# A change to a kernel

A Trainium2 kernel in Tile for eight cores. Each change is traced through the code before it is run; then its result is given, and at the end why.

## The inputs

From the reference program:

~~~python
kernel_name = 'mk_adj_ffn_d1_adj_r2_e09bed'
~~~

The reference program's inputs, by name, type and shape, before any split over the cores:

~~~text
x: bfloat16 [128, 128, 256]
adj: bfloat16 [128, 128]
L0_gnn_Wq: bfloat16 [256, 256]
L0_gnn_bq: bfloat16 [256]
L0_gnn_Wk: bfloat16 [256, 256]
L0_gnn_bk: bfloat16 [256]
L0_gnn_Wv: bfloat16 [256, 256]
L0_gnn_bv: bfloat16 [256]
L0_gnn_Wo: bfloat16 [256, 256]
L0_gnn_bo: bfloat16 [256]
L0_ffn_Wg: bfloat16 [256, 8]
L0_ffn_bg: bfloat16 [8]
L0_ffn_W1: bfloat16 [8, 256, 384]
L0_ffn_b1: bfloat16 [8, 384]
L0_ffn_W2: bfloat16 [8, 384, 256]
L0_ffn_b2: bfloat16 [8, 256]
~~~

## The kernel

This version passes the check below. Parts that the changes do not touch are left out, as marked.

~~~python
import numpy as np
import concourse.bass as bass
from concourse import mybir
from concourse.replica_groups import get_cc_xor_peer_info
BF = mybir.dt.bfloat16
HF = mybir.dt.float16
F32 = mybir.dt.float32
I32 = mybir.dt.int32
U32 = mybir.dt.uint32
ALU = mybir.AluOpType
AF = mybir.ActivationFunctionType
AX = mybir.AxisListType
NB, D, NE, HID = 16, 256, 8, 384
SCALE = float(1.0 / np.sqrt(32.0))
DEN_SCALE = 2.0 ** -14
SEGS = [(0, 10), (10, 16)]
NSEG = len(SEGS)
CAPS = [(b - a) * 128 for a, b in SEGS]
BS = 128
W = D + 4
BIG = 1 << 20
NBLKS = [(2 * 128 * (b - a) - NE) // BS + NE for a, b in SEGS]
NBLK = max(NBLKS)
SEG_OF = [s for s, (a, b) in enumerate(SEGS) for _ in range(a, b)]
CHUNKS = [[(t, t + 2) for t in range(a, b, 2)] for a, b in SEGS]
CHUNK_OF = [(t - t % 2, t - t % 2 + 2) for t in range(NB)]
CLAMPED = "every table entry is clamped on the vector engine to the range given here"
FLAGGED = "the flag is 128 less a sum of 128 zeros and ones"
ROWS = [NE * c + 256 for c in CAPS]
def input_shard_spec():
    return {"x": (("core_a", "core_b", "hbm"), None, None)}
def kernel(tc, ins, outs):
# ... lines 33 to 36 left out
    with contextlib.ExitStack() as st:
        st.enter_context(nc.allow_low_precision(reason="integer-valued indices and counts"))
        cst = st.enter_context(tc.sbuf_pool(name="cst", bufs=1))
        wk = st.enter_context(tc.sbuf_pool(name="wk", bufs=2))
        fk = st.enter_context(tc.sbuf_pool(name="fk", bufs=3))
        ast = st.enter_context(contextlib.ExitStack())
        pa = ast.enter_context(tc.psum_pool(name="pa", bufs=1))
        pn = pa.tile([128, 512], F32, name="pn")
        pxp = pa.tile([128, 2, D], F32, name="pxp")
        ptp = pa.tile([128, 512], HF, name="ptp")
        prr = pn[:, 320:512]
        ast2 = st.enter_context(contextlib.ExitStack())
        pas = ast2.enter_context(tc.psum_pool(name="pas", bufs=1))
        pq = pas.tile([128, 512], F32, name="pq")
        psc = [pas.tile([128, 2, 2, 128], F32, name=f"psc{r}") for r in range(4)]
        x_sb = cst.tile([128, NB, D], BF, name="x_sb")
        wq = cst.tile([128, 2, D], BF, name="wq")
        wkk = cst.tile([128, 2, D], BF, name="wkk")
        wv = cst.tile([128, 2, D], BF, name="wv")
        wo = cst.tile([128, 2, D], BF, name="wo")
        wg = cst.tile([128, 2, NE], BF, name="wg")
        w1 = cst.tile([128, NE * 2 * HID], BF, name="w1")
        w2 = cst.tile([128, NE * 3 * D], BF, name="w2")
        adj = cst.tile([128, 128], BF, name="adj")
        brow = cst.tile([8, 128], BF, name="brow")
        b1r = cst.tile([NE, HID], BF, name="b1r")
        bo_row = cst.tile([1, D], BF, name="bo_row")
        bg_row = cst.tile([128, NE], BF, name="bg_row")
# ... lines 65 to 82 left out
        b2all = cst.tile([128, NE * D], BF, name="b2all")
        zt = cst.tile([128, 2 * W], HF, name="zt")
        nc.vector.memset(zt[:].bitcast(F32), 0.0)
        ztv = zt[:].bitcast(I32).rearrange("p (a w) -> p a w", a=2)
        xn2a = cst.tile([128, NB, W], HF, name="xn2a")
        xn2i = xn2a[:].bitcast(I32)
        xg = [nc.dram_tensor(f"xg{s}", (ROWS[s], W), HF) for s in range(NSEG)]
        yg = [nc.dram_tensor(f"yg{s}", (2 * CAPS[s], D), HF) for s in range(NSEG)]
        def clear(s):
            k = ROWS[s] // 256
            for k0 in range(0, k, 8):
                k1 = min(k, k0 + 8)
                nc.sync.dma_start(out=xg[s][256 * k0:256 * k1, :].rearrange("(k p a) d -> p k (a d)", p=128, a=2),
                                  in_=zt[:].unsqueeze(1).to_broadcast([128, k1 - k0, 2 * W]))
        def late_loads(dep):
            nc.gpsimd.tensor_copy(w1[:, 0:1], dep)
            nc.gpsimd.tensor_copy(w2[:, 0:1], dep)
            nc.gpsimd.tensor_copy(b2all[:, 0:1], dep)
            index_columns()
            clear(0)
            nc.sync.dma_start(out=w1[:].rearrange("p (e c n) -> p e c n", e=NE, c=2), in_=g("ffn_W1").rearrange("e (c p) n -> p e c n", p=128))
            nc.sync.dma_start(out=w2[:].rearrange("p (e c n) -> p e c n", e=NE, c=3), in_=g("ffn_W2").rearrange("e (c p) n -> p e c n", p=128))
            nc.sync.dma_start(out=b2all[:], in_=g("ffn_b2").rearrange("(o e) n -> o (e n)", o=1).to_broadcast([128, NE * D]))
            clear(1)
        idh = cst.tile([128, 128], HF, name="idh")
        idb = cst.tile([128, 128], BF, name="idb")
# ... lines 109 to 112 left out
        mhalf = cst.tile([128, 4], F32, name="mhalf")
        nc.gpsimd.memset(mhalf[:], -0.5)
        row1 = cst.tile([128, 128], HF, name="row1")
        nc.gpsimd.memset(row1[:], 0.0)
        nc.gpsimd.memset(row1[0:1, :], 1.0)
        bo_f = cst.tile([128, D], HF, name="bo_f")
        nc.gpsimd.memset(bo_f[:], 0.0)
        mb = cst.tile([128, 128], BF, name="mb")
        big = 1e9 / SCALE
        nc.vector.tensor_scalar(out=mb[:], in0=adj[:], scalar1=big, scalar2=-big, op0=ALU.mult, op1=ALU.add)
        ones_h = cst.tile([128, 128], HF, name="ones_h")
        nc.gpsimd.memset(ones_h[:], 1.0)
        tri = cst.tile([128, 128], HF, name="tri")
        nc.gpsimd.affine_select(out=tri[:], in_=ones_h[:], pattern=[[1, 128]], compare_op=ALU.is_gt,
                                fill=0.0, base=0, channel_multiplier=-1)
        iota_e = cst.tile([128, NE], F32, name="iota_e")
        iota_i = cst.tile([128, 64], I32, name="iota_i")
        nc.gpsimd.iota(iota_i[:, 0:NE], pattern=[[1, NE]], base=0, channel_multiplier=0)
        nc.vector.tensor_copy(iota_e[:], iota_i[:, 0:NE])
        iota_b = cst.tile([128, NBLK], F32, name="iota_b")
        nc.gpsimd.iota(iota_i[:, 8:8 + NBLK], pattern=[[1, NBLK]], base=0, channel_multiplier=0)
        nc.vector.tensor_copy(iota_b[:], iota_i[:, 8:8 + NBLK])
        iota_p = cst.tile([128, 1], F32, name="iota_p")
# ... lines 136 to 138 left out
        for sg in range(NSEG):
            ebase = cst.tile([128, NE], F32, name=f"ebase{sg}")
            nc.vector.tensor_scalar(out=ebase[:], in0=iota_e[:], scalar1=float(CAPS[sg]), scalar2=None, op0=ALU.mult)
            ebases.append(ebase)
        b256 = cst.tile([128, NBLK], F32, name="b256")
        nc.vector.tensor_scalar(out=b256[:], in0=iota_b[:], scalar1=float(BS), scalar2=None, op0=ALU.mult)
        i256 = cst.tile([128, max(CAPS) // BS], F32, name="i256")
        nc.vector.tensor_scalar(out=i256[:], in0=iota_b[:, 0:max(CAPS) // BS], scalar1=float(BS), scalar2=None, op0=ALU.mult)
        le8 = cst.tile([128, NE, NE], F32, name="le8")
        nc.vector.tensor_tensor(out=le8[:], in0=iota_e[:].unsqueeze(1).to_broadcast([128, NE, NE]),
                                in1=iota_e[:].unsqueeze(2).to_broadcast([128, NE, NE]), op=ALU.is_le)
        bT = cst.tile([128, 8], F32, name="bT")
# ... lines 151 to 153 left out
        bvT = cst.tile([128, 2], BF, name="bvT")
# ... lines 155 to 159 left out
        def index_columns():
            nc.gpsimd.memset(ztv[:, :, 0:1], BIG)
            nc.gpsimd.memset(ztv[:, :, W // 2 - 1:W // 2], BIG)
            for sg, (a, b) in enumerate(SEGS):
                for k, col in ((1, 0), (0, W // 2 - 1)):
                    nc.gpsimd.iota(xn2i[:, a:b, col:col + 1], pattern=[[128, b - a], [0, 1]], base=k * CAPS[sg], channel_multiplier=1)
        x1 = cst.tile([128, NB, D], F32, name="x1")
        oh = cst.tile([128, NB, 2, NE], HF, name="oh")
        posi = cst.tile([128, NB, 2], I32, name="posi")
        gt = cst.tile([128, NB, 2], F32, name="gt")
        mvall = cst.tile([128, NB, 2], F32, name="mvall")
        mxs = cst.tile([128, NB, 8], F32, name="mxs")
        xn = cst.tile([128, NB, D], HF, name="xn")
        v = cst.tile([128, 8, 8, 33], HF, name="v")
        nc.gpsimd.memset(v[:, :, :, 32:33], DEN_SCALE)
        def rstd(mv, n, nm):
            rs = wk.tile([128, n], F32, name="rs" + nm)
            ve = wk.tile([128, n], F32, name="ve" + nm)
            nc.vector.tensor_scalar(out=ve[:], in0=mv[:, :, 1], scalar1=1e-5, scalar2=None, op0=ALU.add)
            nc.gpsimd.tensor_tensor(out=rs[:], in0=ve[:], in1=mhalf[:, 0:n], op=ALU.pow)
            return rs
        mv1, rs1 = {}, {}
        def run(*gs):
            gs = list(gs)
            while gs:
                for x in list(gs):
                    if next(x, 0) == 0:
                        gs.remove(x)
        def seq(*gs):
            for x in gs:
                yield from x
        def ln1_stats(n):
            q, j = n // 4, n % 4
            if j == 0:
                mv1[q] = wk.tile([128, 4, 2], F32, name="mva", bufs=3)
            stt = wk.tile([128, 6], F32, name="stta", bufs=4)
            nc.vector.bn_stats(out=stt[:], in_=x_sb[:, n, :])
            yield 1
            nc.vector.bn_aggr(out=mv1[q][:, j, :], in_=stt[:])
        def ln1_fin(q):
            rs1[q] = rstd(mv1[q], 4, "a")
        def ln1_apply(q):
            for j in range(4):
                nc.vector.tensor_scalar(out=xn[:, 4 * q + j, :], in0=x_sb[:, 4 * q + j, :], scalar1=mv1[q][:, j, 0:1],
                                        scalar2=rs1[q][:, j:j + 1], op0=ALU.subtract, op1=ALU.mult)
                yield 1
        qkv = {}
        def qkv_group(q, bk=None):
            xnT = wk.tile([128, 2, 512], HF, name="xnT")
            qT = wk.tile([128, 2, 512], HF, name="qT")
            kT = wk.tile([128, 2, 512], HF, name="kT")
            qkv[q] = (qT, kT)
            bk = bk or [pq[:]] * 6
            def tr(c):
                for j in range(4):
                    nc.tensor.transpose(ptp[:, 128 * j:128 * j + 128], xn[:, 4 * q + j, 128 * c:128 * c + 128], idh[:])
                nc.vector.tensor_copy(xnT[:, c, :], ptp[:])
            def proj_qk(w, dst, b0, c):
                po = bk[b0 + c]
                for k in range(2):
                    nc.tensor.matmul(po, w[:, k, 128 * c:128 * c + 128], xnT[:, k, :], start=(k == 0), stop=(k == 1))
                nc.scalar.activation(dst[:, c, :], po, AF.Identity, bias=bT[:, b0 + c:b0 + c + 1])
            def proj_v(jj):
                po = bk[4 + jj]
                for j in range(2):
                    for k in range(2):
                        nc.tensor.matmul(po[:, D * j:D * j + D], xnT[:, k, 128 * (2 * jj + j):128 * (2 * jj + j) + 128], wv[:, k, :],
                                         start=(k == 0), stop=(k == 1))
                vs = 4 * (q % 2) + 2 * jj
                nc.scalar.copy(v[:, vs:vs + 2, :, 0:32], po.rearrange("p (j h d) -> p j h d", j=2, h=8))
# ... lines 230 to 232 left out
        def scores(u):
# ... lines 234 to 238 left out
            E_ = wk.tile([128, 4, 2, 2, 128], BF, name="E_")
# ... lines 240 to 251 left out
        def attnv_mm(u, b):
            E_ = Es[u]
            for c in range(2):
                for r in range(4):
                    h = 4 * c + r
                    nc.tensor.matmul(nm[:, h, :], E_[:, r, b, c, :], v[:, (2 * u + b) % 8, h, :], start=True, stop=True)
        def attnv_n(u, b):
            if b == 0:
                ans[u] = wk.tile([128, 2, 8, 32], HF, name="an")
            rec = wk.tile([128, 8], F32, name="rec")
            nc.vector.reciprocal(rec[:], nm[:, :, 32])
            nc.vector.scalar_tensor_tensor(out=ans[u][:, b], in0=nm[:, :, 0:32], scalar=DEN_SCALE,
                                           in1=rec[:].unsqueeze(2).to_broadcast([128, 8, 32]), op0=ALU.mult, op1=ALU.mult)
        mv2s, xn2s, rss, aTs = {}, {}, {}, {}
        tpj = ptp[:].rearrange("p (j c n) -> p j c n", j=2, c=2)
        def proj_t(u):
            an = ans[u]
            for j in range(2):
                for c in range(2):
                    nc.tensor.transpose(tpj[:, j, c, :], an[:, j, 4 * c:4 * c + 4, :].rearrange("p h d -> p (h d)"), idh[:])
        def proj_e(u):
            aT = wk.tile([128, 2, 2, 128], HF, name="aT")
            nc.vector.tensor_copy(aT[:], tpj)
            aTs[u] = aT
        def proj_x(u):
            nc.tensor.matmul(pxp[:], idb[:], x_sb[:, 2 * u:2 * u + 2, :], start=True, stop=False, skip_group_check=True)
            nc.tensor.matmul(pxp[:], row1[:], bo_f[:].unsqueeze(1).to_broadcast([128, 2, D]), start=False, stop=False, skip_group_check=True)
        def proj_o(u):
            aT = aTs.pop(u)
            for j in range(2):
                for c in range(2):
                    nc.tensor.matmul(pxp[:, j, :], aT[:, j, c, :], wo[:, c, :], start=False, stop=(j == 1 and c == 1), skip_group_check=True)
            nc.scalar.copy(x1[:, 2 * u:2 * u + 2, :], pxp[:])
        def ln2_stats(u):
            mv = mvall[:, 2 * u:2 * u + 2, :]
            mv2s[u] = mv
            stt = wk.tile([128, 2, 6], F32, name="sttb")
            for j in range(2):
                nc.vector.bn_stats(out=stt[:, j, :], in_=x1[:, 2 * u + j, :])
                yield 1
            for j in range(2):
                nc.vector.bn_aggr(out=mv[:, j, :], in_=stt[:, j, :])
                yield 1
            rss[u] = rstd(mv, 2, "b")
        def ln2_apply(u):
            mv, rs = mv2s.pop(u), rss.pop(u)
            xn2 = xn2a[:, 2 * u:2 * u + 2, 2:2 + D]
            for j in range(2):
                nc.vector.tensor_scalar(out=xn2[:, j, :], in0=x1[:, 2 * u + j, :], scalar1=mv[:, j, 0:1],
                                        scalar2=rs[:, j:j + 1], op0=ALU.subtract, op1=ALU.mult)
            xn2s[u] = xn2
        def route_t(u):
            xn2 = xn2s[u]
            tp = ptp[:].rearrange("p (c j n) -> p c j n", c=2, j=2)
            for c in range(2):
                for j in range(2):
                    nc.tensor.transpose(tp[:, c, j, :], xn2[:, j, 128 * c:128 * c + 128], idh[:])
        def route_e(u):
            xn2T = wk.tile([128, 2, 256], HF, name="xn2T")
            nc.vector.tensor_copy(xn2T[:], ptp[:].rearrange("p (c n) -> p c n", c=2))
            xn2s[u, "T"] = xn2T
        def route_r(u):
            xn2T = xn2s.pop((u, "T"))
            rp = pxp[:, 0, 0:16].rearrange("p (j e) -> p j e", j=2)
            for j in range(2):
                for c in range(2):
                    nc.tensor.matmul(rp[:, j, :], xn2T[:, c, 128 * j:128 * j + 128], wg[:, c, :],
                                     start=(c == 0), stop=(c == 1), skip_group_check=True)
        acc_prev = [None]
        As = {}
        def route_top(u):
            t = 2 * u
            rp = pxp[:, 0, 0:16].rearrange("p (j e) -> p j e", j=2)
            s = wk.tile([128, 2, NE], F32, name="s")
            nc.vector.tensor_tensor(out=s[:], in0=rp, in1=bg_row[:].unsqueeze(1).to_broadcast([128, 2, NE]), op=ALU.add)
            yield 1
            ix = wk.tile([128, 2, 8], U32, name="ix")
# ... lines 329 to 334 left out
            ixf = wk.tile([128, 2, 2], F32, name="ixf")
# ... lines 336 to 340 left out
            A = wk.tile([128, 2, NE], HF, name="A")
            nc.vector.tensor_tensor(out=A[:], in0=oh[:, t:t + 2, 0, :], in1=oh[:, t:t + 2, 1, :], op=ALU.add)
            As[u] = A
        def route_rank(u):
            t = 2 * u
            A = As.pop(u)
            rk = prr[:, 0:16].rearrange("p (j e) -> p j e", j=2)
            first = t == SEGS[SEG_OF[t]][0]
            for j in range(2):
                nc.tensor.matmul(rk[:, j, :], tri[:], A[:, j, :], start=True, stop=(first and j == 0), skip_group_check=True)
                if not first:
                    nc.tensor.matmul(rk[:, j, :], ones_h[:], acc_prev[0][:], start=False, stop=(j == 0), skip_group_check=True)
                if j == 1:
                    nc.tensor.matmul(rk[:, j, :], ones_h[:], A[:, 0, :], start=False, stop=True, skip_group_check=True)
            acc = wk.tile([128, NE], HF, name="acc", bufs=3)
            nc.vector.tensor_tensor(out=acc[:], in0=A[:, 0, :], in1=A[:, 1, :], op=ALU.add)
            if not first:
                nc.vector.tensor_tensor(out=acc[:], in0=acc[:], in1=acc_prev[0][:], op=ALU.add)
            acc_prev[0] = acc
        def route_pos(u):
            t = 2 * u
            rk = prr[:, 0:16].rearrange("p (j e) -> p j e", j=2)
            rkb = wk.tile([128, 2, NE], F32, name="rkb")
            nc.vector.tensor_tensor(out=rkb[:], in0=rk, in1=ebases[SEG_OF[t]][:].unsqueeze(1).to_broadcast([128, 2, NE]), op=ALU.add)
            yield 1
            tmp = wk.tile([128, 2, 2, NE], F32, name="tmp")
            nc.vector.tensor_tensor(out=tmp[:], in0=oh[:, t:t + 2], in1=rkb[:].unsqueeze(2).to_broadcast([128, 2, 2, NE]), op=ALU.mult)
            yield 1
            nc.vector.tensor_reduce(out=posi[:, t:t + 2, :], in_=tmp[:], axis=AX.X, op=ALU.add)
        def scatter(u, j):
            t = 2 * u
            seg = SEG_OF[t]
            for k, c0 in ((0, 2), (1, 0)):
                inst = nc.gpsimd.indirect_dma_start(
                    out=xg[seg][:, :], out_offset=bass.IndirectOffsetOnAxis(ap=posi[:, t + j, k:k + 1], axis=0),
                    in_=xn2a[:, t + j, c0:c0 + D + 2], in_offset=None, element_offset=c0)
                tc.declare_no_dep(inst.ins, group=f"sc{seg}", reason="scatters write distinct rows")
                tc.add_to_no_dep_group(f"sc{seg}", inst.ins)
        def gates(seg):
            a, b = SEGS[seg]
            TPS = b - a
            d12 = wk.tile([128, TPS], F32, name=f"d12{seg}", bufs=1)
            nc.vector.tensor_tensor(out=d12[:], in0=mxs[:, a:b, 1], in1=mxs[:, a:b, 0], op=ALU.subtract)
            ge = wk.tile([128, TPS], F32, name=f"ge{seg}", bufs=1)
            nc.scalar.activation(ge[:], d12[:], AF.Exp)
            gp = wk.tile([128, TPS], F32, name=f"gp{seg}", bufs=1)
            nc.vector.tensor_scalar(out=gp[:], in0=ge[:], scalar1=1.0, scalar2=None, op0=ALU.add)
            nc.vector.reciprocal(gt[:, a:b, 0], gp[:])
            nc.vector.tensor_tensor(out=gt[:, a:b, 1], in0=gt[:, a:b, 0], in1=ge[:], op=ALU.mult)
        def table(seg, tabs):
            cp = prr[:, 32:40]
            nc.tensor.matmul(cp, ones_h[:], acc_prev[0][:], start=True, stop=True, skip_group_check=True)
            n256, NBLK, CAP = CAPS[seg] // BS, NBLKS[seg], CAPS[seg]
            gtm = wk.tile([128, NE, n256], F32, name=f"gtm{seg}", bufs=1)
            nc.vector.tensor_tensor(out=gtm[:], in0=cp.unsqueeze(2).to_broadcast([128, NE, n256]),
                                    in1=i256[:, 0:n256].unsqueeze(1).to_broadcast([128, NE, n256]), op=ALU.is_gt)
            nbk = wk.tile([128, NE], F32, name="nbk")
            nc.vector.tensor_reduce(out=nbk[:], in_=gtm[:], axis=AX.X, op=ALU.add)
            lm = wk.tile([128, NE, NE], F32, name="lm")
            nc.vector.tensor_tensor(out=lm[:], in0=le8[:], in1=nbk[:].unsqueeze(1).to_broadcast([128, NE, NE]), op=ALU.mult)
            ends = wk.tile([128, NE], F32, name="ends")
            nc.vector.tensor_reduce(out=ends[:], in_=lm[:], axis=AX.X, op=ALU.add)
            geb = wk.tile([128, NBLK, NE], F32, name=f"geb{seg}", bufs=1)
            nc.vector.tensor_tensor(out=geb[:], in0=iota_b[:, 0:NBLK].unsqueeze(2).to_broadcast([128, NBLK, NE]),
                                    in1=ends[:].unsqueeze(1).to_broadcast([128, NBLK, NE]), op=ALU.is_ge)
            ebk = wk.tile([128, NBLK], F32, name=f"ebk{seg}", bufs=1)
            nc.vector.tensor_reduce(out=ebk[:], in_=geb[:], axis=AX.X, op=ALU.add)
            voff = wk.tile([128, NE], F32, name="voff")
            nc.vector.tensor_scalar(out=voff[:], in0=nbk[:], scalar1=-float(BS), scalar2=float(CAP), op0=ALU.mult, op1=ALU.add)
            nc.vector.tensor_tensor(out=geb[:], in0=geb[:], in1=voff[:].unsqueeze(1).to_broadcast([128, NBLK, NE]), op=ALU.mult)
            off = wk.tile([128, NBLK], F32, name=f"off{seg}", bufs=1)
            nc.vector.tensor_reduce(out=off[:], in_=geb[:], axis=AX.X, op=ALU.add)
            nc.vector.tensor_tensor(out=off[:], in0=off[:], in1=b256[:, 0:NBLK], op=ALU.add)
            tbl = wk.tile([1, 3, NBLK], I32, name=f"tbl{seg}", bufs=1)
            nc.vector.tensor_scalar(out=tbl[:, 0, :], in0=off[0:1, :], scalar1=float(NE * CAP), scalar2=None, op0=ALU.min)
            nc.vector.tensor_scalar(out=tbl[:, 1, :], in0=ebk[0:1, :], scalar1=float(NE - 1), scalar2=768.0, op0=ALU.min, op1=ALU.mult)
            nc.vector.tensor_scalar(out=tbl[:, 2, :], in0=ebk[0:1, :], scalar1=float(NE - 1), scalar2=float(D), op0=ALU.min, op1=ALU.mult)
            ohb = wk.tile([NE, NBLK], BF, name=f"ohb{seg}", bufs=1)
            nc.vector.tensor_scalar(out=ohb[:], in0=ebk[0:NE, :], scalar1=iota_p[0:NE, :], scalar2=None, op0=ALU.is_equal)
            yield 1
            bps = prr[:, 48:48 + 3 * NBLK].rearrange("p (c b) -> p c b", c=3)
            for c in range(3):
                nc.tensor.matmul(bps[:, c, :], b1r[:, 128 * c:128 * c + 128], ohb[:], start=True, stop=True, skip_group_check=True)
            yield 1
            bias = wk.tile([128, 3, NBLK], F32, name=f"bias{seg}", bufs=1)
            nc.vector.tensor_copy(bias[:], bps)
            _, offs = nc.values_load_multi_w_load_instructions(tbl[0:1, 0, :], engines=[mybir.EngineType.SP], min_val=0, max_val=NE * CAP,
                skip_runtime_bounds_check_because=CLAMPED)
            tabs.append((offs, tbl, bias))
            yield 1
            gates(seg)
        def table_regs(offs, tbl, bias, eng=mybir.EngineType.DVE):
            _, wofs = nc.values_load_multi_w_load_instructions(tbl[0:1, 1, :], engines=[mybir.EngineType.PE], min_val=0, max_val=(NE - 1) * 768,
                skip_runtime_bounds_check_because=CLAMPED)
            _, eids = nc.values_load_multi_w_load_instructions(tbl[0:1, 2, :], engines=[eng], min_val=0, max_val=(NE - 1) * D,
                skip_runtime_bounds_check_because=CLAMPED)
            return offs, wofs, eids, bias
        xTs, hTs, dis = {}, {}, {}
        xbs = {}
        def blk_ld(seg, b, offs):
            xb = fk.tile([128, W], HF, name=f"xb{seg}", bufs=8 if seg == 0 else NBLKS[1])
            nc.sync.dma_start(out=xb[:], in_=xg[seg][bass.ds(offs[b], BS), :])
            xbs[seg, b] = xb
        def blk_x(pf, tbufs, seg, b, offs, wofs, eids, bias):
            xb = xbs.pop((seg, b))
            tp = pf.tile([128, 2, 128], HF, name="tpb", bufs=tbufs)
            for c in range(2):
                nc.tensor.transpose(tp[:, c, :], xb[:, 2 + 128 * c:130 + 128 * c], idh[:])
            xT = fk.tile([128, 2, 128], HF, name="xT", bufs=5)
            nc.vector.tensor_copy(xT[:], tp[:])
            xi = xb[:].bitcast(I32)
            di = fk.tile([128, 1], I32, name="di", bufs=6)
            nc.vector.scalar_tensor_tensor(out=di[:], in0=xi[:, 0:1], scalar=float(BIG), in1=xi[:, W // 2 - 1:W // 2],
                                           op0=ALU.subtract, op1=ALU.add)
            xTs[seg, b] = xT
            dis[seg, b] = di
        def dyn(w, base, reg, n):
            return w[:, base:base + (NE - 1) * 768 + n][:, bass.ds(reg, n)]
        def blk_h(pf, hbufs, seg, b, offs, wofs, eids, bias):
            xT = xTs.pop((seg, b))
            ps = pf.tile([128, 3, 128], F32, name="ps1", bufs=hbufs)
            for c in range(3):
                for k in range(2):
                    nc.tensor.matmul(ps[:, c, :], dyn(w1, k * HID + 128 * c, wofs[b], 128), xT[:, k, :],
                                     start=(k == 0), stop=(k == 1))
            hT = fk.tile([128, 3, 128], HF, name="hT", bufs=4)
            for c in range(3):
                nc.scalar.activation(hT[:, c, :], ps[:, c, :], AF.Gelu, bias=bias[:, c, b:b + 1])
            hTs[seg, b] = hT
        def blk_y(pf, ybufs, seg, b, offs, wofs, eids, bias):
            hT = hTs.pop((seg, b))
            yp = pf.tile([128, D], F32, name="yp", bufs=ybufs)
            for c in range(3):
                nc.tensor.matmul(yp[:], hT[:, c, :], dyn(w2, c * D, wofs[b], D), start=(c == 0), stop=(c == 2 and seg == 0))
            yb = fk.tile([128, D], HF, name="yb", bufs=8)
            if seg == 0:
                nc.vector.tensor_tensor(out=yb[:], in0=yp[:], in1=b2all[:, bass.ds(eids[b], D)], op=ALU.add)
            else:
                nc.tensor.matmul(yp[:], row1[:], b2all[:, bass.ds(eids[b], D)], start=False, stop=True)
                nc.scalar.copy(yb[:], yp[:])
            inst = nc.gpsimd.indirect_dma_start(
                out=yg[seg][:, :], out_offset=bass.IndirectOffsetOnAxis(ap=dis.pop((seg, b))[:], axis=0),
                in_=yb[:], in_offset=None, bounds_check=2 * CAPS[seg] - 1, oob_is_err=False)
            tc.declare_no_dep(inst.ins, group=f"yc{seg}", reason="every token's two results are distinct rows")
            tc.add_to_no_dep_group(f"yc{seg}", inst.ins)
        def blocks(pf, bufs, seg, b0, b1, tab, lead=2):
            for i in range(b0, b1 + lead):
                if seg == 0 and i == b0:
                    for b in range(b0, min(b0 + 7, b1)):
                        blk_ld(seg, b, tab[0])
                elif seg == 0 and i + 6 < b1:
                    blk_ld(seg, i + 6, tab[0])
                if i < b1:
                    blk_x(pf, bufs[0], seg, i, *tab)
                if b0 <= i - lead + 1 < b1:
                    blk_h(pf, bufs[1], seg, i - lead + 1, *tab)
                if b0 <= i - lead < b1:
                    blk_y(pf, bufs[2], seg, i - lead, *tab)
                    yield 1
        obs = {}
        ysd = {}
        def fetch(c0, c1):
            seg = SEG_OF[c0]
            a = c0 - SEGS[seg][0]
            rows = yg[seg][:, :].rearrange("(k t p) d -> k p t d", k=2, p=128)
            ysd[c0] = []
            for k in range(2):
                y = fk.tile([128, c1 - c0, D], HF, name=f"y{k}", bufs=4)
                (nc.scalar if seg else nc.sync).dma_start(out=y[:], in_=rows[k][:, a:a + c1 - c0, :])
                ysd[c0].append(y)
        def combine(t):
            c0, c1 = CHUNK_OF[t]
            if t == c0:
                obs[c0] = x_sb[:, c0:c1, :]
            ys = ysd[c0]
            nc.vector.scalar_tensor_tensor(out=x1[:, t, :], in0=ys[0][:, t - c0, :], scalar=gt[:, t, 0:1], in1=x1[:, t, :],
                                           op0=ALU.mult, op1=ALU.add)
            nc.vector.scalar_tensor_tensor(out=obs[c0][:, t - c0, :], in0=ys[1][:, t - c0, :], scalar=gt[:, t, 1:2], in1=x1[:, t, :],
                                           op0=ALU.mult, op1=ALU.add)
            if t == c1 - 1:
                send(c0)
        def send(c0):
            dst, recv = landing[c0], sems[c0]
            for arm in tc.SwitchCoreId([mybir.EngineType.Pool]):
                rank = arm.logical % 8
                if rank:
                    peer = get_cc_xor_peer_info(arm.logical, rank, node_id_4=arm.node_id_4)
                    cc.remote_dma(dst[:, rank - 1], obs[c0], remote_sem=recv, pid=peer.peer_pid, routing_id=peer.peer_routing_id,
                                  dma_engine_mask=peer.peer_dma_mask)
                else:
                    cc.wait_entry_barrier(synchronizes=[dst[:]])
                    inc = 0
# ... lines 533 to 536 left out
        def store(c0, c1):
            for arm in tc.SwitchCoreId([mybir.EngineType.SP]):
                if arm.logical % 8 == 0:
                    for r in range(8):
                        src = landing[c0][:, r - 1] if r else obs[c0]
                        nc.sync.dma_start(out=out[16 * r + c0:16 * r + c1].rearrange("b t d -> t b d"), in_=src)
        def attention_flag():
            ok = wk.tile([128, NB], F32, name="ok", bufs=1)
            nc.vector.tensor_scalar(out=ok[:], in0=mvall[:, :, 1], scalar1=1e30, scalar2=None, op0=ALU.is_lt)
            okm = wk.tile([128, 1], HF, name="okm", bufs=1)
            nc.vector.tensor_reduce(out=okm[:], in_=ok[:], axis=AX.X, op=ALU.min)
            nc.tensor.matmul(prr[:, 160:161], ones_h[:], okm[:], start=True, stop=True, skip_group_check=True)
            fl = wk.tile([1, 1], I32, name="fl", bufs=1)
            nc.vector.tensor_scalar(out=fl[:], in0=prr[0:1, 160:161], scalar1=-1.0, scalar2=128.0, op0=ALU.mult, op1=ALU.add)
            return fl
        def exact_path():
            for sg in range(NSEG):
                clear(sg)
                n = 2 * CAPS[sg] // 256
                ztz = wk.tile([128, 2, 512], HF, name="qT")
                nc.vector.memset(ztz[:].bitcast(F32), 0.0)
                nc.sync.dma_start(out=yg[sg][:, :].rearrange("(k p a) d -> p k (a d)", p=128, a=2),
                                  in_=ztz[:, 0:1, :].to_broadcast([128, n, 512]))
            nc.vector.memset(gt[:], 0.0)
            b1T = wk.tile([128, 3, NE], F32, name="b1T", bufs=1)
            if True:
                bk = [pn, ptp, pxp]
                pt = bk[1][:, 0:256].rearrange("p (c n) -> p c n", c=2)
                ptb = bk[1][:].bitcast(BF)[:, 0:256]
                pp = bk[0][:, 0:256].rearrange("p (c n) -> p c n", c=2)
                pS = bk[0][:, 256:384]
# ... lines 568 to 570 left out
                idf = wk.tile([128, 128], F32, name="idf", bufs=1)
# ... lines 572 to 575 left out
                with tc.For_i(0, NB, 1) as i:
                    at = lambda t: t[:, bass.ds(i, 1), :].rearrange("p o d -> p (o d)")
                    xi = wk.tile([128, 2, 512], HF, name="xnT")
                    nc.vector.tensor_copy(xi[:, 0, 0:D], at(xn))
                    for c in range(2):
                        nc.tensor.transpose(pt[:, c, :], xi[:, 0, 128 * c:128 * c + 128], idh[:])
                    xT = fk.tile([128, 2, 128], HF, name="xT", bufs=5)
                    nc.vector.tensor_copy(xT[:], pt)
                    qk = []
                    for w, nm_, b0 in ((wq, "qT", 0), (wkk, "kT", 2)):
                        tf = wk.tile([128, 2, 512], HF, name=nm_)
                        f = tf[:].rearrange("p c n -> p (c n)").bitcast(F32)[:, 0:256].rearrange("p (c n) -> p c n", c=2)
                        for c in range(2):
                            for k in range(2):
                                nc.tensor.matmul(pp[:, c, :], w[:, k, 128 * c:128 * c + 128], xT[:, k, :], start=(k == 0), stop=(k == 1))
                            nc.scalar.activation(f[:, c, :], pp[:, c, :], AF.Identity, bias=bT[:, b0 + c:b0 + c + 1])
                        qk.append(f)
                    vt = wk.tile([128, 2, 8, 32], HF, name="an")
                    vf = vt[:].rearrange("p a h d -> p (a h d)").bitcast(F32)
                    for k in range(2):
                        nc.tensor.matmul(po, xT[:, k, :], wv[:, k, :], start=(k == 0), stop=(k == 1))
                    nc.vector.tensor_copy(vf, po)
                    sA = wk.tile([128, 4, 2, 2, 128], BF, name="E_")
                    sf = sA[:].rearrange("p a b c n -> p (a b c n)").bitcast(F32)
                    sB = wk.tile([128, 4, 2, 2, 128], BF, name="E_")
                    pf_ = sB[:].rearrange("p a b c n -> p (a b c n)").bitcast(F32)
                    mx = wk.tile([128, 3, 8], F32, name="mxx")
                    for h in range(8):
                        c, r = h // 4, h % 4
                        sh = sf[:, 128 * h:128 * h + 128]
                        nc.tensor.matmul(pS, qk[0][32 * r:32 * r + 32, c, :], qk[1][32 * r:32 * r + 32, c, :], start=True, stop=True)
                        nc.vector.tensor_tensor(out=sh, in0=pS, in1=mb[:], op=ALU.add)
                        nc.vector.tensor_reduce(out=mx[:, 0, h:h + 1], in_=sh, axis=AX.X, op=ALU.max)
                        nc.vector.tensor_scalar(out=sh, in0=sh, scalar1=mx[:, 0, h:h + 1], scalar2=None, op0=ALU.subtract)
                        nc.scalar.activation(sh, sh, AF.Exp, scale=SCALE)
                        nc.vector.tensor_reduce(out=mx[:, 1, h:h + 1], in_=sh, axis=AX.X, op=ALU.add)
                        nc.vector.reciprocal(mx[:, 2, h:h + 1], mx[:, 1, h:h + 1])
                        nc.vector.tensor_scalar(out=sh, in0=sh, scalar1=mx[:, 2, h:h + 1], scalar2=None, op0=ALU.mult)
                        nc.tensor.transpose(pT, sh, idf[:])
                        nc.vector.tensor_copy(pf_[:, 128 * h:128 * h + 128], pT)
                        nc.tensor.matmul(po[:, 32 * h:32 * h + 32], pf_[:, 128 * h:128 * h + 128], vf[:, 32 * h:32 * h + 32],
                                         start=True, stop=True, skip_group_check=True)
                    av = wk.tile([128, 2, 2, 128], BF, name="aT")
                    nc.vector.tensor_copy(av[:, 0].rearrange("p c n -> p (c n)"), po)
                    for c in range(2):
                        nc.tensor.transpose(ptb[:, 128 * c:128 * c + 128], av[:, 0, c, :], idb[:])
                    nc.vector.tensor_copy(av[:, 1].rearrange("p c n -> p (c n)"), ptb[:, 0:256])
                    nc.tensor.matmul(py, row1[:], bo_f[:], start=True, stop=False)
                    for c in range(2):
                        nc.tensor.matmul(py, av[:, 1, c, :], wo[:, c, :], start=False, stop=(c == 1))
                    nc.vector.tensor_tensor(out=at(x1), in0=py, in1=at(x_sb), op=ALU.add)
                    stt = wk.tile([128, 6], F32, name="stx")
                    nc.vector.bn_stats(out=stt[:], in_=at(x1))
                    mv = wk.tile([128, 1, 2], F32, name="mvx")
                    nc.vector.bn_aggr(out=mv[:, 0, :], in_=stt[:])
                    rs = rstd(mv, 1, "x")
                    xn2 = fk.tile([128, D], HF, name="yb", bufs=8)
                    nc.vector.tensor_scalar(out=xn2[:], in0=at(x1), scalar1=mv[:, 0, 0:1], scalar2=rs[:], op0=ALU.subtract, op1=ALU.mult)
                    for c in range(2):
                        nc.tensor.transpose(pt[:, c, :], xn2[:, 128 * c:128 * c + 128], idh[:])
                    x2T = fk.tile([128, 2, 128], HF, name="xT", bufs=5)
                    nc.vector.tensor_copy(x2T[:], pt)
                    for k in range(2):
                        nc.tensor.matmul(po[:, 0:NE], x2T[:, k, :], wg[:, k, :], start=(k == 0), stop=(k == 1))
                    lg = wk.tile([128, NE], F32, name="lgx")
                    nc.vector.tensor_tensor(out=lg[:], in0=po[:, 0:NE], in1=bg_row[:], op=ALU.add)
                    m8 = wk.tile([128, NE], F32, name="m8x")
                    nc.vector.max(out=m8[:], in_=lg[:])
                    ix = wk.tile([128, NE], U32, name="ixx")
                    nc.vector.max_index(out=ix[:], in_max=m8[:], in_values=lg[:])
                    ixf = wk.tile([128, 2], F32, name="ixfx")
                    nc.vector.tensor_copy(ixf[:], ix[:, 0:2])
                    gg = wk.tile([128, 3], F32, name="ggx")
                    nc.vector.tensor_tensor(out=gg[:, 0:1], in0=m8[:, 1:2], in1=m8[:, 0:1], op=ALU.subtract)
                    nc.scalar.activation(gg[:, 1:2], gg[:, 0:1], AF.Exp)
                    nc.vector.tensor_scalar(out=gg[:, 2:3], in0=gg[:, 1:2], scalar1=1.0, scalar2=None, op0=ALU.add)
                    nc.vector.reciprocal(gg[:, 0:1], gg[:, 2:3])
                    nc.vector.tensor_tensor(out=gg[:, 1:2], in0=gg[:, 0:1], in1=gg[:, 1:2], op=ALU.mult)
                    we = wk.tile([128, 2, NE], F32, name="wex")
                    for k in range(2):
                        nc.vector.tensor_scalar(out=we[:, k, :], in0=iota_e[:], scalar1=ixf[:, k:k + 1], scalar2=gg[:, k:k + 1],
                                                op0=ALU.is_equal, op1=ALU.mult)
                    nc.vector.tensor_tensor(out=we[:, 0, :], in0=we[:, 0, :], in1=we[:, 1, :], op=ALU.add)
                    for e in range(NE):
                        hT = fk.tile([128, 3, 128], HF, name="hT", bufs=4)
                        for c in range(3):
                            for k in range(2):
                                o = e * 768 + k * HID + 128 * c
                                nc.tensor.matmul(pS, w1[:, o:o + 128], x2T[:, k, :], start=(k == 0), stop=(k == 1))
                            nc.scalar.activation(hT[:, c, :], pS, AF.Gelu, bias=b1T[:, c, e:e + 1])
                        for c in range(3):
                            o = e * 768 + c * D
                            nc.tensor.matmul(py, hT[:, c, :], w2[:, o:o + D], start=(c == 0), stop=(c == 2))
                        yt = wk.tile([128, 2, 8, 32], HF, name="an")
                        yf = yt[:].rearrange("p a h d -> p (a h d)").bitcast(F32)
                        nc.vector.tensor_tensor(out=yf, in0=py, in1=b2all[:, D * e:D * e + D], op=ALU.add)
                        nc.vector.scalar_tensor_tensor(out=at(x1), in0=yf, scalar=we[:, 0, e:e + 1], in1=at(x1), op0=ALU.mult, op1=ALU.add)
        for i in range(14):
            nc.tensor.matmul(pq[:], zt[:, 0:128], zt[:, 0:512], start=True, stop=True)
        run(*[ln1_stats(n) for n in range(4)])
        ln1_fin(0)
        run(ln1_apply(0))
        ms = st.enter_context(contextlib.ExitStack())
        ms.enter_context(tc.manual_schedule(engines={mybir.EngineType.PE, mybir.EngineType.Activation, mybir.EngineType.DVE, mybir.EngineType.Pool}))
        bank = lambda t: t[:].rearrange("p b c n -> p (b c n)")
        g0 = qkv_group(0, [pq[:], pn[:], pxp[:].rearrange("p a n -> p (a n)"), bank(psc[3]), pq[:], pn[:]])
        for i, f in enumerate(g0[:6]):
            f()
            if i == 2:
                late_loads(qkv[0][0][:, 0, 0:1])
        scores(0)
        for f in g0[6:]:
            f()
        run(*[ln1_stats(n) for n in range(4, 8)])
        ln1_fin(1)
        run(*[ln1_stats(n) for n in range(8, 12)])
        run(ln1_apply(1))
        ln1_fin(2)
        mkqkv = lambda gq: qkv_group(gq, [pq[:], pn[:], pq[:], pq[:], pn[:], pq[:]]) if gq < NB // 4 else [lambda: None] * 8
        pcn = mkqkv(1)
        for f in pcn[:3]:
            f()
        tabs, gens = [], []
        NPRE = 12
        NU = NB // 2
        pc = []
        nop = lambda: None
        def step(lst):
            for ge in list(lst):
                if next(ge, 0) == 0:
                    lst.remove(ge)
        none = lambda: iter(())
        for u in range(NU + 3):
            if u == NU:
                ms.close()
                ast2.close()
            gq = u // 2 + 1
            even = u % 2 == 0
# ... lines 714 to 741 left out
            if live(u - 2):
                route_t(u - 2)
            run(route_pos(u - 3) if live(u - 3) else none(), ln2_stats(u - 1) if live(u - 1) else none())
            if live(u - 2):
                route_e(u - 2)
            if live(u - 3):
                scatter(u - 3, 0)
                scatter(u - 3, 1)
            (pcn[3] if even else pc[6])()
            if live(u - 2):
                route_r(u - 2)
            (pcn[4] if even else pc[7])()
            fill = none()
            if not even and gq + 2 < NB // 4:
                fill = seq(*[ln1_stats(4 * (gq + 2) + i) for i in range(4)])
            elif even and gq + 1 < NB // 4:
                fill = ln1_apply(gq + 1)
            run(route_top(u - 2) if live(u - 2) else none(), fill)
            if not even and gq + 2 < NB // 4:
                ln1_fin(gq + 2)
            (pcn[5] if even else pcn[2])()
            if live(u - 3) and any(2 * (u - 3) + 2 == b for _, b in SEGS):
                gens.append(table(SEG_OF[2 * (u - 3)], tabs))
            step(gens)
        while gens:
            step(gens)
        flag = attention_flag()
        tabs[0] = table_regs(*tabs[0])
        bad = nc.values_load(flag[0:1, 0:1], min_val=0, max_val=128, skip_runtime_bounds_check_because=FLAGGED)
        pf = ast2.enter_context(tc.psum_pool(name="pf", bufs=1, reuse_waits="tile"))
        FB = (1, 2, 2)
        run(blocks(pf, FB, 0, 0, NPRE, tabs[0]))
        with tc.If(bad > 0):
            exact_path()
        ms = st.enter_context(contextlib.ExitStack())
        ms.enter_context(tc.manual_schedule(engines={mybir.EngineType.PE, mybir.EngineType.Activation, mybir.EngineType.DVE, mybir.EngineType.Pool, mybir.EngineType.SP}))
        nxt = 0
        for i, _ in enumerate(blocks(pf, FB, 0, NPRE, NBLKS[0], tabs[0], 3)):
            while i >= 3 and nxt < min(NBLKS[1], 2 * (i - 2)):
                blk_ld(1, nxt, tabs[1][0])
                nxt += 1
        for b in range(nxt, NBLKS[1]):
            blk_ld(1, b, tabs[1][0])
        tabs[1] = table_regs(*tabs[1], eng=mybir.EngineType.PE)
        firsts = [a for ch in CHUNKS for a, _ in ch]
        landing = {a: cst.tile([128, 7, b - a, D], BF, name=f"ev{a}") for ch in CHUNKS for a, b in ch}
        cc = st.enter_context(tc.collective(replica_groups=[list(range(8))], shared_outs=[landing[a][:] for a in firsts], sems=len(firsts)))
        sems = dict(zip(firsts, cc.sems))
        done = []
        def steps(seg):
            chs = CHUNKS[seg]
            for c in chs[:2]:
                fetch(*c)
            yield 1
            for i, c in enumerate(chs):
                if i + 2 < len(chs):
                    fetch(*chs[i + 2])
                for t in range(*c):
                    combine(t)
                    yield 1
                done.append(c)
        prev = steps(0)
        for b, _ in enumerate(blocks(pf, FB, 1, 0, NBLKS[1], tabs[1], 3)):
            if b > 0 and next(prev, 0) == 0 or len(done) > 1:
                if done:
                    store(*done.pop(0))
        run(prev)
        ms.close()
        for _ in steps(1):
            if done:
                store(*done.pop(0))
        while done:
            store(*done.pop(0))
~~~

## The check

Each version is built for the chip and then run in the instruction-level simulator with its race detector on. The run must end, and the outputs must be finite and agree with the reference within bounds. A version can fail by a data race, a semaphore race, a deadlock, NaN or inf, wrong values, a read of memory that it has not written, or a refusal by the build. The simulator fills memory that was never written with NaN and refuses most reads of bytes that still belong to an earlier tile. Tile gives a tile its slot at its first write; tiles of one tag take their slots in the order in which the code first writes them, while other ready work may be reordered; a deadlock over slots is found when the kernel is built.

## Change 1, to the kernel above

~~~diff
--- before.py
+++ after.py
@@ -435,19 +435,20 @@
             _, eids = nc.values_load_multi_w_load_instructions(tbl[0:1, 2, :], engines=[eng], min_val=0, max_val=(NE - 1) * D,
                 skip_runtime_bounds_check_because=CLAMPED)
             return offs, wofs, eids, bias
-        xTs, hTs, dis = {}, {}, {}
+        xTs, hTs, dis, pfs = {}, {}, {}, []
         xbs = {}
         def blk_ld(seg, b, offs):
             xb = fk.tile([128, W], HF, name=f"xb{seg}", bufs=8 if seg == 0 else NBLKS[1])
             nc.sync.dma_start(out=xb[:], in_=xg[seg][bass.ds(offs[b], BS), :])
             xbs[seg, b] = xb
-        def blk_x(pf, tbufs, seg, b, offs, wofs, eids, bias):
+        def blk_x(tp, seg, b, offs, wofs, eids, bias):
             xb = xbs.pop((seg, b))
-            tp = pf.tile([128, 2, 128], HF, name="tpb", bufs=tbufs)
+            if tp is None:
+                tp = pfs[0].tile([128, 2, 128], HF, name="tpb")[:]
             for c in range(2):
                 nc.tensor.transpose(tp[:, c, :], xb[:, 2 + 128 * c:130 + 128 * c], idh[:])
             xT = fk.tile([128, 2, 128], HF, name="xT", bufs=5)
-            nc.vector.tensor_copy(xT[:], tp[:])
+            nc.vector.tensor_copy(xT[:], tp)
             xi = xb[:].bitcast(I32)
             di = fk.tile([128, 1], I32, name="di", bufs=6)
             nc.vector.scalar_tensor_tensor(out=di[:], in0=xi[:, 0:1], scalar=float(BIG), in1=xi[:, W // 2 - 1:W // 2],
@@ -456,9 +457,10 @@
             dis[seg, b] = di
         def dyn(w, base, reg, n):
             return w[:, base:base + (NE - 1) * 768 + n][:, bass.ds(reg, n)]
-        def blk_h(pf, hbufs, seg, b, offs, wofs, eids, bias):
+        def blk_h(ps, seg, b, offs, wofs, eids, bias):
             xT = xTs.pop((seg, b))
-            ps = pf.tile([128, 3, 128], F32, name="ps1", bufs=hbufs)
+            if ps is None:
+                ps = pfs[0].tile([128, 3, 128], F32, name="ps1", bufs=2)[:]
             for c in range(3):
                 for k in range(2):
                     nc.tensor.matmul(ps[:, c, :], dyn(w1, k * HID + 128 * c, wofs[b], 128), xT[:, k, :],
@@ -467,35 +469,38 @@
             for c in range(3):
                 nc.scalar.activation(hT[:, c, :], ps[:, c, :], AF.Gelu, bias=bias[:, c, b:b + 1])
             hTs[seg, b] = hT
-        def blk_y(pf, ybufs, seg, b, offs, wofs, eids, bias):
+        def blk_y(yp, seg, b, offs, wofs, eids, bias):
             hT = hTs.pop((seg, b))
-            yp = pf.tile([128, D], F32, name="yp", bufs=ybufs)
+            if yp is None:
+                yp = pfs[0].tile([128, D], F32, name="yp", bufs=2)[:]
             for c in range(3):
-                nc.tensor.matmul(yp[:], hT[:, c, :], dyn(w2, c * D, wofs[b], D), start=(c == 0), stop=(c == 2 and seg == 0))
+                nc.tensor.matmul(yp, hT[:, c, :], dyn(w2, c * D, wofs[b], D), start=(c == 0), stop=(c == 2 and seg == 0))
             yb = fk.tile([128, D], HF, name="yb", bufs=8)
             if seg == 0:
-                nc.vector.tensor_tensor(out=yb[:], in0=yp[:], in1=b2all[:, bass.ds(eids[b], D)], op=ALU.add)
+                nc.vector.tensor_tensor(out=yb[:], in0=yp, in1=b2all[:, bass.ds(eids[b], D)], op=ALU.add)
             else:
-                nc.tensor.matmul(yp[:], row1[:], b2all[:, bass.ds(eids[b], D)], start=False, stop=True)
-                nc.scalar.copy(yb[:], yp[:])
+                nc.tensor.matmul(yp, row1[:], b2all[:, bass.ds(eids[b], D)], start=False, stop=True)
+                nc.scalar.copy(yb[:], yp)
             inst = nc.gpsimd.indirect_dma_start(
                 out=yg[seg][:, :], out_offset=bass.IndirectOffsetOnAxis(ap=dis.pop((seg, b))[:], axis=0),
                 in_=yb[:], in_offset=None, bounds_check=2 * CAPS[seg] - 1, oob_is_err=False)
             tc.declare_no_dep(inst.ins, group=f"yc{seg}", reason="every token's two results are distinct rows")
             tc.add_to_no_dep_group(f"yc{seg}", inst.ins)
-        def blocks(pf, bufs, seg, b0, b1, tab, lead=2):
-            for i in range(b0, b1 + lead):
-                if seg == 0 and i == b0:
-                    for b in range(b0, min(b0 + 7, b1)):
+        wide = []
+        def blocks(seg, tab, lead=3):
+            n = NBLKS[seg]
+            for i in range(n + lead):
+                if seg == 0:
+                    for b in range(0 if i == 0 else i + 6, min(i + 7, n)):
                         blk_ld(seg, b, tab[0])
-                elif seg == 0 and i + 6 < b1:
-                    blk_ld(seg, i + 6, tab[0])
-                if i < b1:
-                    blk_x(pf, bufs[0], seg, i, *tab)
-                if b0 <= i - lead + 1 < b1:
-                    blk_h(pf, bufs[1], seg, i - lead + 1, *tab)
-                if b0 <= i - lead < b1:
-                    blk_y(pf, bufs[2], seg, i - lead, *tab)
+                if i < n:
+                    blk_x(ptp[:, 0:256].rearrange("p (c n) -> p c n", c=2) if wide and i % 2 else None, seg, i, *tab)
+                if 0 <= i - lead + 1 < n:
+                    b = i - lead + 1
+                    blk_h(pn[:, 0:384].rearrange("p (c n) -> p c n", c=3) if wide and b % 3 == 2 else None, seg, b, *tab)
+                if 0 <= i - lead < n:
+                    b = i - lead
+                    blk_y(pxp[:, 0, :] if wide and b % 3 == 2 else None, seg, b, *tab)
                     yield 1
         obs = {}
         ysd = {}
@@ -558,6 +563,11 @@
                 nc.sync.dma_start(out=yg[sg][:, :].rearrange("(k p a) d -> p k (a d)", p=128, a=2),
                                   in_=ztz[:, 0:1, :].to_broadcast([128, n, 512]))
             nc.vector.memset(gt[:], 0.0)
+            for xb in xbs.values():
+                for col in (0, W // 2 - 1):
+                    nc.vector.memset(xb[:].bitcast(I32)[:, col:col + 1], BIG)
+            for di in dis.values():
+                nc.vector.memset(di[:], BIG)
             b1T = wk.tile([128, 3, NE], F32, name="b1T", bufs=1)
             if True:
                 bk = [pn, ptp, pxp]
@@ -768,16 +778,17 @@
         flag = attention_flag()
         tabs[0] = table_regs(*tabs[0])
         bad = nc.values_load(flag[0:1, 0:1], min_val=0, max_val=128, skip_runtime_bounds_check_because=FLAGGED)
-        pf = ast2.enter_context(tc.psum_pool(name="pf", bufs=1, reuse_waits="tile"))
-        FB = (1, 2, 2)
-        run(blocks(pf, FB, 0, 0, NPRE, tabs[0]))
-        with tc.If(bad > 0):
-            exact_path()
-        ms = st.enter_context(contextlib.ExitStack())
-        ms.enter_context(tc.manual_schedule(engines={mybir.EngineType.PE, mybir.EngineType.Activation, mybir.EngineType.DVE, mybir.EngineType.Pool, mybir.EngineType.SP}))
+        pf = st.enter_context(tc.psum_pool(name="pf", bufs=1, reuse_waits="tile"))
+        pfs.append(pf)
         nxt = 0
-        for i, _ in enumerate(blocks(pf, FB, 0, NPRE, NBLKS[0], tabs[0], 3)):
-            while i >= 3 and nxt < min(NBLKS[1], 2 * (i - 2)):
+        for i, _ in enumerate(blocks(0, tabs[0])):
+            if i == NPRE:
+                with tc.If(bad > 0):
+                    exact_path()
+                ms = st.enter_context(contextlib.ExitStack())
+                ms.enter_context(tc.manual_schedule(engines={mybir.EngineType.PE, mybir.EngineType.Activation, mybir.EngineType.DVE, mybir.EngineType.Pool, mybir.EngineType.SP}))
+                wide.append(1)
+            while i >= NPRE + 3 and nxt < min(NBLKS[1], 2 * (i - NPRE - 2)):
                 blk_ld(1, nxt, tabs[1][0])
                 nxt += 1
         for b in range(nxt, NBLKS[1]):
@@ -801,7 +812,7 @@
                     yield 1
                 done.append(c)
         prev = steps(0)
-        for b, _ in enumerate(blocks(pf, FB, 1, 0, NBLKS[1], tabs[1], 3)):
+        for b, _ in enumerate(blocks(1, tabs[1])):
             if b > 0 and next(prev, 0) == 0 or len(done) > 1:
                 if done:
                     store(*done.pop(0))
~~~

### Trace

**Step 1. The hunks, in order.**
- `pfs = []` is added, a list that is to hold the PSUM pool.
- `blk_x`, `blk_h` and `blk_y` take a ready PSUM access pattern, or `None` and then a tile from `pfs[0]`: tags `tpb` (pool default 1), `ps1` (2), `yp` (2).
- `blocks(seg, tab, lead=3)` covers all blocks of a segment; when `wide` is filled, `ptp`, `pn` and `pxp` serve as further buffers.
- `exact_path` writes `BIG` into index columns of pending `xb` tiles and into pending `di` tiles.
- The main part enters `pf` in `st`, runs one generator for segment 0, and places the `If`, the manual schedule and `wide` at `i == NPRE`.
- Segment 1 calls the new `blocks`.

**Step 2. PSUM space.** `ast` is still open, so `pn` (2048 bytes), `pxp` (2*256*4 = 2048) and `ptp` (1024) hold three banks. `ast2.close()` at `u == NU` freed `pq` and the four `psc`. `pf` needs `tpb` 1, `ps1` 2 (1536 bytes each, one bank), and `yp` 2, five in all. 3 + 5 = 8 banks, exactly what the PSUM page of the Trainium skill gives per partition. It fits.

**Step 3. Pool nesting.** `pf` is entered in `st` after `ast2` was emptied, and the second `ms` is entered after `pf`. Unwinding `st` leaves them in reverse order. `pfs.append(pf)` comes before the first `next` on the generator, so `pfs[0]` exists when `blk_x` first runs.

**Step 4. Generator trips for segment 0.** `NBLKS[0]` = (2560 - 8)//128 + 8 = 27. The `yield` stands under `if 0 <= i - lead < n`, so the first yield is at inner i = 3, after `blk_y` of block 0; enumerate index equals the y block.
- Inner 0 loads blocks 0 to 6 and transposes 0. Inner 1 loads 7, x 1. Inner 2 loads 8, x 2, h 0. Inner 3 loads 9, x 3, h 1, y 0.
- Inner 15 loads 21, x 15, h 13, y 12, and yields index 12: the `If` is traced here.
- Inner 20 loads 26. From 21 the range is empty (`range(27, 27)`). Inner 29 does y 26, index 26.
Every block is loaded, transposed, multiplied and stored once.

**Step 5. Slots of the rotating tags.** At inner i, `xb` i to i+6 are live: seven of 8. `xT` i, i-1, i-2 are live out of 5. `hT` i-2 and i-3 are live out of 4. `di` i to i-3 out of 6. `di` i needs the scatter of i-6, traced at inner i-3, so no slot waits on later code. `tpb` has one buffer: transposes of i wait for the copy of i-1, which the Vector engine has before its add for i-4. PE's y of i-3 waits on Gelu of i-3, traced one trip earlier. No cycle.

**Step 6. What is live across the `If`.** At index 12, `xbs` holds 16 to 21, `dis` holds 13 to 15, `xTs` holds 14 and 15, `hTs` holds 13. Formerly the pipeline was drained here. `exact_path` allocates under the same tags: `xT` (`bufs=5`), `hT` (`bufs=4`), `yb` (`bufs=8`). Could it run out? `xT` has 3 free slots, `hT` has 3, and `yb` has all, once their scatters end. In the loop `hT` of expert e is last read by the `py` matmuls of that same expert, so three slots suffice. That holds if a slot is taken from the free ones, rather than strictly in turn; in strict turn the fourth `hT` would want the slot of block 13, read only after the `If`. Tile describes its allocator as handing out slots from a free pool, so this closes in favour, with some residue.

**Step 7. Values when the slow branch runs.** Is stale data from blocks 13 on scattered into the zeroed `yg`? Pending `xb` get `BIG` in columns 0 and `W // 2 - 1`, so `di` becomes BIG - BIG + BIG = 2^20. Pending `di` 13 to 15 are set to 2^20 directly. Both exceed `bounds_check=2 * CAPS[seg] - 1` with `oob_is_err=False`, so nothing is written. Blocks 22 to 26 and all of segment 1 load from `xg` after `clear(sg)`, whose `zt` rows carry `BIG`. Blocks 0 to 12 scattered before the zeroing DMA in trace order, on tracked `yg`. `gt` is zero, so x1 passes through. 2^20 is exact in fp32, and the memset targets are 4-byte SBUF columns (byte offsets 0 and 516), legal for VectorE.

**Step 8. Values on the fast branch.** With `bad` equal to 0 the tiles keep their data, and the live `hT`, `xT`, `di` were written before the `If`. Their readers follow it with tracked dependencies.

**Step 9. The wide buffers.** First trips after `wide.append(1)`: inner 16 has x 16 in `tpb`, h 14 (14 % 3 = 2) in `pn[:, 0:384]`, y 13 in `yp`. Inner 17 has x 17 in `ptp`, h 15 in `ps1`, y 14 in `pxp[:, 0, :]`. Types match: `ptp` is HF like the transpose input, `pn` and `pxp` are F32. 384 floats are 1536 bytes, inside one bank.
Does anything else still use those banks? `prr` is a view of `pn`, columns 320 to 511, overlapping 320 to 383. Its last readers are `bias` from `bps` and `fl` in `attention_flag`, both traced before the segment loop. The same tile handle is used, so dependencies are tracked.

**Step 10. Accumulation bits.** The PSUM page says a starting matmul clears the bits of the whole bank on its quadrants. In `pn` each c group completes (k = 0, 1) before the next starts, so a later clear hurts no open sum. In `pxp` the group of y runs c = 0 to 2, and for segment 1 the `row1` matmul with `start=False` follows; no other user of `pxp` comes between. Groups of `yp` and `ps` lie in different banks.

**Step 11. Engine order under manual scheduling with wide.** `pn` is reused every third block: h 17 at inner 19 waits for Gelu of 14, issued at inner 16. `pxp`: y 17 at inner 20 waits for the read of y 14 at inner 17, by DVE (segment 0) or ACT (segment 1). `ptp`: x 19 waits for the copy of 17. All waits point backward. Between segments, segment 1 x 1 in `ptp` waits for x 25's copy, also earlier.

**Step 12. Segment 1 loads.** Formerly the inner index 3 meant block 15 and gave bound 2. Now i = 15 gives 2*(15 - 14) = 2. At i = 26 the bound is min(19, 24) = 19, and `xb1` has 19 slots. `tabs[1][0]` was set by `table`, drained by `while gens`. These loads are traced after the `If`, hence after `clear(1)` there.

**Step 13. Left-out lines.** Parts of `exact_path`, `qkv_group`, `route_top`, `scores` and `send` are missing; nothing here rests on them.

**Step 14. Weighing.** No access was found unordered, unwritten or out of shape. The riskiest access is tiles living across the `If`, above all `hT` 13 with the slow path's own `hT`; the free-pool allocation and three spare slots close it. The risk that remains is a build deadlock there. The forecast is a pass.

Verdict before the run: it passes the check (chance of passing: 75 in 100).

### Result

The version deadlocked.

~~~text
concourse.bass_interp.DeadlockException: Deadlock detected!
Tile hT_2352 (needed by I-2140, BassTileConditionalBlock from kernel.py::786) is waiting for a slot of tag 'hT' (without tag= or offset=, a tile's tag is its name) of pool 'fk' (bufs=4); only 1 of that tag's slots is held (by hT_2127), but this control-flow block can't start until as many are free as its body uses.
If the tiles on a line above must be live at the same time, raise bufs= for their tag or give some of them another tag.
Core 0, ins I-2483, InstDMACopy from kernel.py::442 deadlocked waiting for instruction I-2146, InstDMACopy from kernel.py::95 to complete in instruction I-2483
Core 0, ins I-2483, InstDMACopy from kernel.py::442 deadlocked waiting for instruction I-2143, InstDMACopy from kernel.py::95 to complete in instruction I-2483
Core 0, ins I-2488, InstTensorCopy from kernel.py::451 deadlocked waiting for instruction I-2331, InstTensorCopy from kernel.py::647 to start in instruction I-2488
Core 0, ins I-2490, InstTensorScalarPtr from kernel.py::454 deadlocked waiting for instruction I-2158, InstMemset from kernel.py::568 to complete in instruction I-2490
Core 0, ins I-2490, InstTensorScalarPtr from kernel.py::454 deadlocked waiting for instruction I-2159, InstMemset from kernel.py::568 to complete in instruction I-2490
Core 0, ins I-2490, InstTensorScalarPtr from kernel.py::454 deadlocked waiting for instruc
~~~

## Trying a fix

The message says that the conditional block at line 786 cannot start until as many `hT` slots are free as its body uses, while `hT_2127` holds one of four. The change places `exact_path()` at `i == NPRE`, index 12, inner trip 15. That trip has written `hT` of block 13 by `blk_h`, but its `blk_y` comes after the `If`. The body creates an `hT` for each of eight experts and so takes all four slots; only three can be free, and the fourth is released only behind the block. The repair must let the body use at most three. Creating one `hT` before the expert loop does so without more SBUF. Across the `If`, `xT` holds two of five against two created; `yb` and the `wk` tags hold nothing that needs later code. The message's end is cut.

~~~diff
--- before.py
+++ after.py
@@ -667,6 +667,6 @@
                                                 op0=ALU.is_equal, op1=ALU.mult)
                     nc.vector.tensor_tensor(out=we[:, 0, :], in0=we[:, 0, :], in1=we[:, 1, :], op=ALU.add)
+                    hT = fk.tile([128, 3, 128], HF, name="hT", bufs=4)
                     for e in range(NE):
-                        hT = fk.tile([128, 3, 128], HF, name="hT", bufs=4)
                         for c in range(3):
                             for k in range(2):
~~~

The body now needs one `hT` slot with three free, and the block can start while block 13 keeps its own. Each expert rewrites the same tile after the previous expert's `py` matmuls, which tracked dependencies order, so values stay. `xT` needs two of three free slots. A second fault could lie hidden in the pipeline after the `If`, in the wide PSUM buffers or in the new memsets, but none shows in the printed lines; a pass is likely. Chance of passing: 85 in 100.

The patched version passed the check.

The run confirms that one `hT` before `for e in range(NE)` lets the block start; the patched version was not run on a chip. It cures the fault for the check and gives up `hT` rotation between experts. "must let the body use at most three" holds while `bufs=4` stays and block 13 is left across the `If`. In `wk`, "hold nothing that needs later code" is false: segment 0's `bias` is read later, but the printed body takes no such tag.

## Why change 1 failed

The rule that decides is the message's own: where the body itself creates the tiles of a tag that it uses, as with `hT` here, a control-flow block starts only with as many of that tag's slots free as its body uses, even where fewer would do for the tiles alive at one time. In the first kernel the same `hT` line was safe because `run(blocks(pf, FB, 0, 0, NPRE, tabs[0]))` finished every block it had started, 0 to 11, before the `If`, leaving no `hT` waiting for code behind it.

On a chip. The build stops while the instructions are being ordered, so no program exists and nothing reaches a chip.

The trace in hindsight. Step 6 went wrong. It correctly listed `hTs` holding 13 at the `If` and asked whether the tag could run out, then closed with "three slots suffice". That counted the tiles alive at one time inside the body and assumed that the block may start with three free slots and rotate through them, as straight-line code would. It never set the eight tiles of `for e in range(NE)` against `bufs=4`. The page of notes has conditional blocks scheduled as discrete units, which was a reason to count for the whole block; the exact slot condition came with the message.

Step 14 repeated the error by resting the forecast on "three spare slots". The residue that step 6 named, a strict-turn order, was not the mechanism either. The block trips of step 4 hold, and they place block 13 across the `If`.

To carry over. When a change lets pipelined tiles stay live across a Tile `If`, count for each shared tag the tiles the body creates, Python loops unrolled and the count capped at the tag's `bufs`, against the slots left free at entry. Slots may rotate inside the block, but where the body itself creates the tiles of a tag that it uses, the block does not start on fewer free slots than that count. A tile that is dead before the next is written can be created once, before the Python loop, and then counts once.
